# A change to a kernel

A Trainium2 kernel in raw Bass. Each change is traced through the code before it is run; then its result is given, and at the end why.

## The inputs

From the reference program:

~~~python
kernel_name = 'mk_conv_seq_d1_conv_nchw256_r4_849ad8'
_drawn_inputs = setup_inputs
def setup_inputs(seed: int=0):
    np.random.seed(seed)
    _w = jnp.asarray
    def _rec_inputs():
        import jax
        import jax.numpy as jnp
        _gk = jax.random.key(seed)
        x = -0.0003957 + 1 * jax.random.normal(jax.random.fold_in(_gk, 1), (16, 64, 56, 56), jnp.float32)
        return x
    x = _rec_inputs()
    def _L0_conv_setup():
        import jax, jax.numpy as jnp
        import numpy as np
        EPS = 1e-05
        CG_GROUPS = 4
        CG_ALPHA = 2.0
        def conv3x3(x, w, stride=1):
            return jax.lax.conv_general_dilated(x, w, window_strides=(stride, stride), padding=((1, 1), (1, 1)), dimension_numbers=('NCHW', 'OIHW', 'NCHW'))
        def qconv_cg(x, w, theta):
            cin = x.shape[1]
            base = cin // CG_GROUPS
            yp = conv3x3(x[:, :base], w[:, :base])
            yr = conv3x3(x[:, base:], w[:, base:])
            d = jax.nn.sigmoid(CG_ALPHA * (yp - theta[None, :, None, None]))
            return yp + d * yr
        def bn(x, gamma, beta, mean, var):
            inv = gamma * jax.lax.rsqrt(var + EPS)
            return x * inv[None, :, None, None] + (beta - mean * inv)[None, :, None, None]
        key = jax.random.key(seed)
        k0, k1, k2 = jax.random.split(key, 3)
        C = 64
        x = jax.random.normal(k0, (16, C, 56, 56), jnp.float32)
        scale = 1.0 / np.sqrt(C * 9)
        w_a = jax.random.normal(k1, (C, C, 3, 3), jnp.float32) * scale
        w_b = jax.random.normal(k2, (C, C, 3, 3), jnp.float32) * scale
        z = jnp.zeros((C,), jnp.float32)
        o = jnp.ones((C,), jnp.float32)
        return dict(x=x, w_a=w_a, theta_a=z, gamma_a=o, beta_a=z, mean_a=z, var_a=o, w_b=w_b, theta_b=z, gamma_b=o, beta_b=z, mean_b=z, var_b=o)
    _L0_conv_all = _L0_conv_setup()
    _L0_conv_in = {k: v for k, v in _L0_conv_all.items() if k in ('w_a', 'theta_a', 'gamma_a', 'beta_a', 'mean_a', 'var_a', 'w_b', 'theta_b', 'gamma_b', 'beta_b', 'mean_b', 'var_b')}
    del _L0_conv_all
    return {'x': x, 'L0_conv_w_a': _L0_conv_in['w_a'], 'L0_conv_theta_a': _L0_conv_in['theta_a'], 'L0_conv_gamma_a': _L0_conv_in['gamma_a'], 'L0_conv_beta_a': _L0_conv_in['beta_a'], 'L0_conv_mean_a': _L0_conv_in['mean_a'], 'L0_conv_var_a': _L0_conv_in['var_a'], 'L0_conv_w_b': _L0_conv_in['w_b'], 'L0_conv_theta_b': _L0_conv_in['theta_b'], 'L0_conv_gamma_b': _L0_conv_in['gamma_b'], 'L0_conv_beta_b': _L0_conv_in['beta_b'], 'L0_conv_mean_b': _L0_conv_in['mean_b'], 'L0_conv_var_b': _L0_conv_in['var_b']}
def setup_inputs(seed=0):
    import zlib
    import numpy as np
    out = dict(_drawn_inputs(seed))
    spreads = {'L0_conv_theta_a': (0.0, 0.428),
     'L0_conv_gamma_a': (1.0, 0.2),
     'L0_conv_beta_a': (0.0, 0.1),
     'L0_conv_mean_a': (0.0, 0.1),
     'L0_conv_var_a': (1.0, 0.2),
     'L0_conv_theta_b': (0.0, 0.352),
     'L0_conv_gamma_b': (1.0, 0.2),
     'L0_conv_beta_b': (0.0, 0.1),
     'L0_conv_mean_b': (0.0, 0.1),
     'L0_conv_var_b': (1.0, 0.2)}
    factors = {}
    for name, (base, spread) in spreads.items():
        noise = np.random.default_rng([zlib.crc32(name.encode()), seed]).standard_normal(out[name].shape)
        drawn = base * np.exp(spread * noise) if base else spread * noise
        out[name] = jnp.asarray(drawn.astype(out[name].dtype))
    for name, factor in factors.items():
        out[name] = (out[name] * factor).astype(out[name].dtype)
    return out
~~~

## The kernel

This version passes the check below.

~~~python
from contextlib import ExitStack
import concourse.bass as bass
from concourse import mybir
ALU = mybir.AluOpType
ACT = mybir.ActivationFunctionType
F32 = mybir.dt.float32
F32R = mybir.dt.float32r
P = 128
EPS = 1e-5
ALPHA = 2.0
GROUPS = 4
TAPS = 3
RING = 4
BANK = 512
def gated_conv_pair_kernel(nc, x, w_a, theta_a, gamma_a, beta_a, mean_a, var_a,
                           w_b, theta_b, gamma_b, beta_b, mean_b, var_b, out):
    B, C, H, W = x.shape
    assert 2 * C == P and H % 8 == 0
    BASE = C // GROUPS
    MID = 2 * BASE
    SLOTS = H // 2
    HALF = SLOTS // 2
    BLK = HALF // 2
    N = BLK * W
    PADW = W + 2
    assert N <= BANK and 4 * MID == P and 8 * BASE == P
    with ExitStack() as ctx:
        def sb(name, shape, dt=F32):
            return ctx.enter_context(nc.sbuf_tensor(name, shape, dt))
        def sem(name):
            return ctx.enter_context(nc.semaphore(name))
        x_pair = sb("x_pair", [P, RING * SLOTS * W])
        h_pair = sb("h_pair", [P, SLOTS, W])
        win_mid = [sb(f"win_mid{k}", [P, SLOTS, W]) for k in range(2)]
        win_be = [sb(f"win_be{k}", [P, SLOTS, W]) for k in range(2)]
        mid_hi = [sb(f"mid_hi{k}", [P, SLOTS, PADW], F32R) for k in range(2)]
        mid_lo = [sb(f"mid_lo{k}", [P, SLOTS, PADW], F32R) for k in range(2)]
        base_hl = [sb(f"base_hl{k}", [P, SLOTS, PADW], F32R) for k in range(2)]
        last_lh = [sb(f"last_lh{k}", [P, SLOTS, PADW], F32R) for k in range(2)]
        gate = sb("gate", [P, 2, 2, N])
        gated = sb("gated", [P, 2, 2, N])
        mixed = sb("mixed", [P, 2, 2, N])
        rows_out = sb("rows_out", [P, HALF, 2, W])
        w_nat = [sb(f"w_nat{k}", [C, C, TAPS, TAPS]) for k in range(2)]
        SECTIONS = ((BASE, MID), (0, BASE), (C - BASE, BASE))
        w_pad = [[sb(f"w_pad{k}_{t}", [C, TAPS, TAPS + 2, n]) for t, (c0, n) in enumerate(SECTIONS)]
                 for k in range(2)]
        w_hi = [[sb(f"w_hi{k}_{t}", [P, TAPS, P], F32R) for t in range(3)] for k in range(2)]
        w_lo = [[sb(f"w_lo{k}_{t}", [P, TAPS, P], F32R) for t in range(3)] for k in range(2)]
        ident = sb("ident", [C, C])
        prm_rows = sb("prm_rows", [10, P])
        prm = sb("prm", [P, 2, 5])
        veps = sb("veps", [P, 2])
        rvar = sb("rvar", [P, 2])
        rstd0 = sb("rstd0", [P, 2])
        sq = sb("sq", [P, 2])
        corr = sb("corr", [P, 2])
        rstd = sb("rstd", [P, 2])
        inv = sb("inv", [P, 2])
        mi = sb("mi", [P, 2])
        shift = sb("shift", [P, 2])
        gate_bias = sb("gate_bias", [P, 2])
        psum = ctx.enter_context(nc.psum_tensor("acc", [P, 8, BANK], F32))
        w_landed = [sem(f"w_landed{c}") for c in "ab"]
        prm_landed = sem("prm_landed")
        ident_ready = sem("ident_ready")
        wpad_ready = sem("wpad_ready")
        wt_ready = sem("wt_ready")
        whi_ready = sem("whi_ready")
        wlo_ready = sem("wlo_ready")
        prmdup_ready = sem("prmdup_ready")
        prmT_ready = sem("prmT_ready")
        rvar_ready = sem("rvar_ready")
        rstd0_ready = sem("rstd0_ready")
        prm_chain = sem("prm_chain")
        consts_ready = sem("consts_ready")
        rows_zero = sem("rows_zero")
        cols_zero = sem("cols_zero")
        x_landed = sem("x_landed")
        pool_base_landed = sem("pool_base_landed")
        x_early = [sem(f"x_early{i}") for i in range(2)]
        mid_landed = [sem(f"mid_landed{t}") for t in range(2)]
        base_landed = [sem(f"base_landed{t}") for t in range(2)]
        last_landed = [sem(f"last_landed{t}") for t in range(2)]
        hi_ready = [sem(f"hi_ready{c}") for c in "ab"]
        lo_ready = [sem(f"lo_ready{c}") for c in "ab"]
        yp_ready = [sem(f"yp_ready{c}") for c in "ab"]
        yr_ready = [sem(f"yr_ready{c}") for c in "ab"]
        gate_ready = [sem(f"gate_ready{c}") for c in "ab"]
        gated_ready = [sem(f"gated_ready{c}") for c in "ab"]
        mixed_ready = [sem(f"mixed_ready{c}") for c in "ab"]
        resid_ready = sem("resid_ready")
        h_ready = sem("h_ready")
        out_ready = sem("out_ready")
        out_stored = [sem(f"out_stored{g}") for g in range(2)]
        def halves(i, g):
            return 2 * i + g + 1
        SPLITS = 3
        def splits(i, g, n=SPLITS):
            return 2 * SPLITS * i + SPLITS * g + n
        WIN_DMAS = 4
        def tile_set(k, i):
            turned = isinstance(i, int) and i == (0, B - 1)[k]
            return k if turned else 1 - k
        def landed(k, i, dmas):
            turned = isinstance(i, int) and i == (0, B - 1)[k]
            users = ((1, B)[k] if turned else (i, i + 2)[k])
            return 16 * dmas * users
        def user_before(k, i, inner):
            if not on(i, inner, 1, B - 1 + (k == 0)):
                return None if k == 0 else (0, i)
            return None if k == 0 and not on(i, inner, 2, B) else (k, i - 1)
        def x_at(i):
            start = (i % RING) * (SLOTS * W)
            return x_pair[:, bass.ds(start, SLOTS * W)]
        def weight_parts(t):
            U, L = slice(P // 2, P), slice(0, P // 2)
            return ((slice(0, P), slice(0, P)),) if t == 0 else ((L, L), (U, L))
        def half_slots(g):
            return slice(g * HALF, (g + 1) * HALF)
        def banks(g, kind):
            b = 4 * g + 2 * kind
            return psum[:, b:b + 2, 0:N]
        FIRST, LAST = 0, B + 1
        def steps(eng, body):
            body(0)
            body(1)
            with eng.Fori(2, B - 2) as i:
                body(i, True)
            for i in range(B - 2, B + 2):
                body(i)
        def on(i, inner, low, high):
            return inner or low <= i < high
        def load_windows(eng, k, i, take, row_dims=False, parts=("base", "last", "mid")):
            t = tile_set(k, i)
            for part in parts:
                dst, p0, n, c0, landed_in = {
                    "base": (win_be[t], 0, BASE, 0,
                             pool_base_landed if eng is nc.gpsimd else base_landed[t]),
                    "mid": (win_mid[t], 0, MID, BASE, mid_landed[t]),
                    "last": (win_be[t], P // 2, BASE, C - BASE, last_landed[t])}[part]
                for r in range(4):
                    q = (r + 1) % 2
                    off = (r - 1 - q) // 2
                    lo, hi = max(0, -off), min(SLOTS, SLOTS - off)
                    to = dst[p0 + r * n:p0 + (r + 1) * n, lo:hi, :]
                    eng.dma_start(to if row_dims else to.rearrange("c s w -> c (s w)"),
                                  take(q, c0, n, lo + off, hi + off)).then_inc(landed_in, 16)
        def windows_from(pair):
            return lambda q, c0, n, s0, s1: pair[q * C + c0:q * C + c0 + n, s0 * W:s1 * W]
        def wait_windows_split(eng, k, i, inner):
            before = user_before(k, i, inner)
            if before:
                eng.wait_ge(hi_ready[before[0]], splits(before[1], 1))
                eng.wait_ge(lo_ready[before[0]], splits(before[1], 1))
        def pool_helps(i):
            return isinstance(i, int) and i in (0, B - 1)
        h_flat = h_pair[:].rearrange("p s w -> p (s w)")
        block = ctx.enter_context(nc.Block())
        @block.sync
        def _(sp):
            x_rows = x.rearrange("b c (s q) w -> b q c s w", q=2)
            out_rows = out.rearrange("b c (g s) w -> b g c (s w)", g=2)
            def load_x(i, done=x_landed):
                for q in range(2):
                    dst = x_at(i)[q * C:(q + 1) * C, :].rearrange("c (s w) -> c s w", w=W)
                    src = x_rows[bass.ds(i, 1), q].rearrange("b c s w -> (b c) s w")
                    sp.dma_start(dst, src).then_inc(done, 16)
            def store(i, g):
                sp.wait_ge(out_ready, 2 * halves(i, g))
                dst = out_rows[bass.ds(i, 1), g].rearrange("b c n -> (b c) n")
                sp.dma_start(dst, rows_out[g * C:(g + 1) * C].rearrange("c s q w -> c (s q w)")
                             ).then_inc(out_stored[g], 16)
            for k, w in enumerate((w_a, w_b)):
                sp.dma_start(w_nat[k][:].rearrange("o i a b -> o (i a b)"),
                             w.rearrange("o i a b -> o (i a b)")).then_inc(w_landed[k], 16)
            sp.wait_ge(rows_zero, 1)
            for i in range(2):
                load_windows(sp, 0, i,
                             lambda q, c0, n, s0, s1: x_rows[i, q, c0:c0 + n, s0:s1], True)
            load_x(2)
            def body(i, inner=False):
                if on(i, inner, 1, B - 1):
                    sp.wait_ge(x_landed, 32 * i)
                    wait_windows_split(sp, 0, i + 1, inner)
                    load_windows(sp, 0, i + 1, windows_from(x_at(i + 1)))
                if not inner and i == 1:
                    load_x(0, x_early[0])
                if on(i, inner, 2, B + 2):
                    store(i - 2, 1)
                if on(i, inner, 1, B - 2):
                    if on(i, inner, 2, B):
                        sp.wait_ge(resid_ready, halves(i - 2, 1))
                    load_x(i + 2)
                if on(i, inner, 0, B):
                    sp.wait_ge(h_ready, halves(i, 1))
                    wait_windows_split(sp, 1, i, inner)
                    load_windows(sp, 1, i, windows_from(h_flat),
                                 parts=("last", "mid") if pool_helps(i) else ("base", "last", "mid"))
                if not inner and i == 1:
                    load_x(1, x_early[1])
                if on(i, inner, 1, B + 1):
                    store(i - 1, 0)
            steps(sp, body)
            for g in range(2):
                sp.wait_ge(out_stored[g], 16 * B)
        @block.gpsimd
        def _(pool):
            nc.gpsimd.memset(ident[:], 0.0).then_inc(ident_ready, 1)
            pool.wait_ge(ident_ready, 1)
            nc.gpsimd.affine_select(out=ident[:], in_=ident[:], compare_op=ALU.not_equal, fill=1.0,
                                    base=0, pattern=[[-1, C]], channel_multiplier=1
                                    ).then_inc(ident_ready, 1)
            rows = [theta_a, gamma_a, beta_a, mean_a, var_a, theta_b, gamma_b, beta_b, mean_b, var_b]
            for n, v in enumerate(rows):
                pool.dma_start(prm_rows[n:n + 1, 0:C], v.rearrange("(a c) -> a c", a=1)
                               ).then_inc(prm_landed, 16)
            def body(i):
                pool.wait_ge(h_ready, halves(i, 1))
                wait_windows_split(pool, 1, i, False)
                load_windows(nc.gpsimd, 1, i, windows_from(h_flat), parts=("base",))
            body(0)
            body(B - 1)
        @block.tensor
        def _(pe):
            pe.wait_ge(ident_ready, 2)
            for k in range(2):
                for t, (c0, n) in enumerate(SECTIONS):
                    pe.wait_ge(wpad_ready, 2 * (3 * k + t + 1))
                    for dx in range(TAPS):
                        for q in range(2):
                            last = pe.transpose(
                                psum[0:4 * n, 4 * k + t, (2 * dx + q) * C:(2 * dx + q + 1) * C],
                                w_pad[k][t][:, dx, 1 - q:5 - q, :].rearrange("o r c -> o (r c)"),
                                ident[:])
                    last.then_inc(wt_ready, 1)
            pe.wait_ge(wlo_ready, 5)
            def conv(k, i, g):
                t = tile_set(k, i)
                U, L = slice(P // 2, P), slice(0, P // 2)
                def unit(kind, m, w, dx, rows, b, start=False, stop=False):
                    s0 = g * HALF + b * BLK
                    return pe.matmul(psum[:, 4 * g + 2 * kind + b, 0:N], w[rows, dx],
                                     m[rows, s0:s0 + BLK, dx:dx + W], start=start, stop=stop)
                pe.wait_ge(hi_ready[k], splits(i, g, 1))
                pe.wait_ge(lo_ready[k], splits(i, g, 1))
                for dx in range(TAPS):
                    for b in range(2):
                        unit(0, base_hl[t], w_hi[k][1], dx, slice(0, P), b, start=(dx == 0))
                pe.wait_ge(hi_ready[k], splits(i, g, 2))
                for dx in range(TAPS):
                    for b in range(2):
                        mm = unit(0, base_hl[t], w_lo[k][1], dx, L, b, stop=(dx == TAPS - 1))
                        unit(1, last_lh[t], w_lo[k][2], dx, U, b, start=(dx == 0))
                mm.then_inc(yp_ready[k], 1)
                pe.wait_ge(lo_ready[k], splits(i, g, 2))
                for dx in range(TAPS):
                    for b in range(2):
                        unit(1, last_lh[t], w_hi[k][2], dx, slice(0, P), b)
                pe.wait_ge(hi_ready[k], splits(i, g, 3))
                for w in (w_hi, w_lo):
                    for dx in range(TAPS):
                        for b in range(2):
                            unit(1, mid_hi[t], w[k][0], dx, slice(0, P), b)
                pe.wait_ge(lo_ready[k], splits(i, g, 3))
                for dx in range(TAPS):
                    for b in range(2):
                        mm = unit(1, mid_lo[t], w_hi[k][0], dx, slice(0, P), b, stop=(dx == TAPS - 1))
                mm.then_inc(yr_ready[k], 1)
                if isinstance(i, int) and (k, i, g) == (0, 0, 0):
                    pe.wait_ge(prmdup_ready, 1)
                    pe.transpose(psum[:, 7, 0:10], prm_rows[:, :], ident[0:10, 0:10]
                                 ).then_inc(prmT_ready, 1)
            def body(i, inner=False):
                for g in range(2):
                    if on(i, inner, 0, B):
                        if on(i, inner, 2, B):
                            pe.wait_ge(mixed_ready[1], halves(i - 2, g))
                        elif i == 1:
                            pe.wait_ge(mixed_ready[0], halves(0, g))
                        conv(0, i, g)
                        if not inner and i == 0 and g == 0:
                            pe.wait_ge(wlo_ready, 10)
                            pe.wait_ge(rvar_ready, 1)
                for g in range(2):
                    if on(i, inner, 1, B + 1):
                        if on(i, inner, 0, B):
                            pe.wait_ge(mixed_ready[0], halves(i, g))
                        else:
                            pe.wait_ge(mixed_ready[1], halves(i - 2, g))
                        conv(1, i - 1, g)
            steps(pe, body)
        @block.scalar
        def _(act):
            def weights_hi(k):
                for t in range(3):
                    act.wait_ge(wt_ready, 3 * k + t + 1)
                    for dst, src in weight_parts(t):
                        nc.scalar.activation(w_hi[k][t][dst].rearrange("p t m -> p (t m)"),
                                             psum[src, 4 * k + t, 0:TAPS * P], ACT.Copy
                                             ).then_inc(whi_ready, 1)
            def split_hi(k, i, g, inner, parts=range(SPLITS)):
                s = half_slots(g)
                U, L = slice(P // 2, P), slice(0, P // 2)
                t = tile_set(k, i)
                before = user_before(k, i, inner)
                if 0 in parts and before:
                    act.wait_ge(yr_ready[before[0]], halves(before[1], g))
                for n in parts:
                    if g == 0 and n == 0:
                        act.wait_ge(base_landed[t], landed(k, i, WIN_DMAS) - (64 if k else 0))
                        if k == 1 and pool_helps(i):
                            act.wait_ge(pool_base_landed, 64 if i == 0 else 128)
                    if g == 0 and n == 2:
                        act.wait_ge(mid_landed[t], landed(k, i, WIN_DMAS))
                    if g == 0 and n == 1:
                        act.wait_ge(last_landed[t], landed(k, i, WIN_DMAS))
                    dst, src = ((base_hl[t][L], win_be[t][L]), (last_lh[t][U], win_be[t][U]),
                                (mid_hi[t][:], win_mid[t][:]))[n]
                    nc.scalar.activation(dst[:, s, 1:1 + W], src[:, s, :], ACT.Copy
                                         ).then_inc(hi_ready[k], 1)
            def open_gate(k, i, g):
                act.wait_ge(yp_ready[k], halves(i, g))
                nc.scalar.activation(gate[:, g], banks(g, 0), ACT.Sigmoid, scale=ALPHA,
                                     bias=gate_bias[:, k:k + 1]).then_inc(gate_ready[k], 1)
            def norm_h(i, g, inner):
                act.wait_ge(mixed_ready[0], halves(i, g))
                if on(i, inner, 1, B):
                    act.wait_ge(mid_landed[tile_set(1, i - 1)], landed(1, i - 1, WIN_DMAS))
                    act.wait_ge(last_landed[tile_set(1, i - 1)], landed(1, i - 1, WIN_DMAS))
                    act.wait_ge(base_landed[tile_set(1, i - 1)], landed(1, i - 1, WIN_DMAS) - 64)
                    if not inner and i == 1:
                        act.wait_ge(pool_base_landed, 64)
                nc.scalar.activation(h_pair[:, half_slots(g), :].rearrange("p (b s) w -> p b (s w)", b=2),
                                     mixed[:, g], ACT.Relu, scale=inv[:, 0:1],
                                     bias=shift[:, 0:1]).then_inc(h_ready, 1)
            def finish(i, g, inner):
                act.wait_ge(resid_ready, halves(i, g))
                if on(i, inner, 1, B):
                    act.wait_ge(out_stored[g], 16 * i)
                for q in range(2):
                    nc.scalar.activation(
                        rows_out[g * C:(g + 1) * C, :, q, :],
                        gated[q * C:(q + 1) * C, g].rearrange("c b (s w) -> c (b s) w", w=W),
                        ACT.Relu, bias=shift[q * C:(q + 1) * C, 1:2]).then_inc(out_ready, 1)
            weights_hi(0)
            act.wait_ge(cols_zero, 1)
            split_hi(0, 0, 0, False)
            weights_hi(1)
            split_hi(0, 0, 1, False)
            act.wait_ge(rvar_ready, 2)
            nc.scalar.activation(rstd0[:], rvar[:], ACT.Sqrt).then_inc(rstd0_ready, 1)
            act.wait_ge(consts_ready, 1)
            def body(i, inner=False):
                a, b = on(i, inner, 0, B), on(i, inner, 1, B + 1)
                if not inner and i == 0:
                    for g in range(2):
                        open_gate(0, 0, g)
                        split_hi(0, 1, g, False)
                        norm_h(0, g, False)
                    return
                for g in range(2):
                    nxt = (1, i - 1, g) if b and (inner or i < B or g) else None
                    if nxt:
                        split_hi(*nxt, inner)
                    if a:
                        open_gate(0, i, g)
                    if g == 0 and on(i, inner, 2, B + 2):
                        finish(i - 2, 1, inner)
                    if g == 1 and a:
                        norm_h(i, 0, inner)
                for g in range(2):
                    nxt = (0, i + 1, g) if on(i, inner, 1, B - 1) else None
                    if nxt:
                        split_hi(*nxt, inner)
                    if b:
                        open_gate(1, i - 1, g)
                    if g == 0 and a:
                        norm_h(i, 1, inner)
                    if g == 1 and b:
                        finish(i - 1, 0, inner)
                if not inner and i == B - 1:
                    split_hi(1, i, 0, False)
            steps(act, body)
        @block.vector
        def _(dve):
            for k in range(2):
                for t in (win_mid[k], win_be[k]):
                    for s in (0, SLOTS - 1):
                        last = nc.vector.memset(t[:, s, :], 0.0)
            last.then_inc(rows_zero, 1)
            for k in range(2):
                for t in (mid_hi[k], mid_lo[k], base_hl[k], last_lh[k]):
                    last = nc.vector.memset(t[:, :, 0:PADW:PADW - 1].bitcast(F32), 0.0)
            last.then_inc(cols_zero, 1)
            for k in range(2):
                dve.wait_ge(w_landed[k], 16)
                for t, (c0, n) in enumerate(SECTIONS):
                    nc.vector.memset(w_pad[k][t][:, :, 0:5:4, :], 0.0).then_inc(wpad_ready, 1)
                    nc.vector.tensor_copy(w_pad[k][t][:, :, 1:4, :],
                                          w_nat[k][:, c0:c0 + n].rearrange("o i a b -> o b a i")
                                          ).then_inc(wpad_ready, 1)
            def weights_lo(k):
                made = 0
                for t in range(3):
                    made += len(weight_parts(t))
                    dve.wait_ge(whi_ready, 5 * k + made)
                    for dst, src in weight_parts(t):
                        hi = w_hi[k][t][dst].rearrange("p t m -> p (t m)")
                        nc.vector.tensor_tensor(w_lo[k][t][dst].rearrange("p t m -> p (t m)"),
                                                psum[src, 4 * k + t, 0:TAPS * P], hi.bitcast(F32),
                                                ALU.subtract).then_inc(wlo_ready, 1)
            chain = [0]
            def link(ins):
                chain[0] += 1
                ins.then_inc(prm_chain, 1)
                dve.wait_ge(prm_chain, chain[0])
            def batch_norms():
                dve.wait_ge(prmT_ready, 1)
                nc.vector.tensor_copy(prm[:].rearrange("p k n -> p (k n)"), psum[:, 7, 0:10]
                                      ).then_inc(rvar_ready, 1)
                dve.wait_ge(rvar_ready, 1)
                theta, gamma, beta, mean, var = (prm[:, :, n] for n in range(5))
                link(nc.vector.tensor_scalar(veps[:], var, EPS, None, ALU.add))
                nc.vector.reciprocal(rvar[:], veps[:]).then_inc(rvar_ready, 1)
                dve.wait_ge(rstd0_ready, 1)
                link(nc.vector.tensor_tensor(sq[:], rstd0[:], rstd0[:], ALU.mult))
                link(nc.vector.tensor_tensor(corr[:], sq[:], veps[:], ALU.mult))
                link(nc.vector.tensor_scalar(corr[:], corr[:], -0.5, 1.5, ALU.mult, ALU.add))
                link(nc.vector.tensor_tensor(rstd[:], rstd0[:], corr[:], ALU.mult))
                link(nc.vector.tensor_tensor(inv[:], gamma, rstd[:], ALU.mult))
                link(nc.vector.tensor_tensor(mi[:], mean, inv[:], ALU.mult))
                link(nc.vector.tensor_tensor(shift[:], beta, mi[:], ALU.subtract))
                nc.vector.tensor_scalar(gate_bias[:], theta, -ALPHA, None, ALU.mult
                                        ).then_inc(consts_ready, 1)
            def split_lo(k, i, g):
                s = half_slots(g)
                t = tile_set(k, i)
                mid, be = win_mid[t], win_be[t]
                U, L = slice(P // 2, P), slice(0, P // 2)
                for n, dst, src, hi in ((1, base_hl[t][U], be[L], base_hl[t][L]),
                                        (2, last_lh[t][L], be[U], last_lh[t][U]),
                                        (3, mid_lo[t][:], mid[:], mid_hi[t][:])):
                    dve.wait_ge(hi_ready[k], splits(i, g, n))
                    nc.vector.tensor_tensor(dst[:, s, 1:1 + W], src[:, s, :],
                                            hi[:, s, 1:1 + W].bitcast(F32), ALU.subtract
                                            ).then_inc(lo_ready[k], 1)
            def mix(k, i, g, inner):
                dve.wait_ge(gate_ready[k], halves(i, g))
                dve.wait_ge(yr_ready[k], halves(i, g))
                if k == 0:
                    if on(i, inner, 2, B):
                        dve.wait_ge(out_ready, 2 * halves(i - 2, g))
                else:
                    if on(i, False, B - 1, B) and not inner:
                        dve.wait_ge(out_ready, 2 * halves(i - 1, g))
                nc.vector.tensor_tensor(gated[:, g], gate[:, g], banks(g, 1), ALU.mult
                                        ).then_inc(gated_ready[k], 1)
                dve.wait_ge(gated_ready[k], halves(i, g))
                if k == 1:
                    dve.wait_ge(h_ready, halves(i + 1, g) if (inner or i + 1 < B) else 2 * B)
                nc.vector.tensor_tensor(mixed[:, g], gated[:, g], banks(g, 0), ALU.add
                                        ).then_inc(mixed_ready[k], 1)
                if k == 1:
                    if isinstance(i, int) and i == 0:
                        dve.wait_ge(x_early[0], 32)
                    dve.wait_ge(mixed_ready[1], halves(i, g))
                    xs = x_at(i).rearrange("p (g b n) -> p g b n", g=2, b=2)[:, g]
                    nc.vector.scalar_tensor_tensor(gated[:, g], mixed[:, g], inv[:, 1:2], xs,
                                                   ALU.mult, ALU.add).then_inc(resid_ready, 1)
            weights_lo(0)
            dve.wait_ge(cols_zero, 1)
            split_lo(0, 0, 0)
            dve.wait_ge(prm_landed, 160)
            nc.vector.tensor_copy(prm_rows[:, C:P], prm_rows[:, 0:C]).then_inc(prmdup_ready, 1)
            weights_lo(1)
            split_lo(0, 0, 1)
            batch_norms()
            def body(i, inner=False):
                a, b = on(i, inner, 0, B), on(i, inner, 1, B + 1)
                if not inner and i == 0:
                    for g in range(2):
                        mix(0, 0, g, False)
                        split_lo(0, 1, g)
                    return
                for g in range(2):
                    if g == 0 and on(i, inner, 2, B + 2):
                        mix(1, i - 2, 1, inner)
                    if g == 1 and a:
                        mix(0, i, 0, inner)
                    if b and (inner or i < B or g):
                        split_lo(1, i - 1, g)
                for g in range(2):
                    if g == 0 and a:
                        mix(0, i, 1, inner)
                    if g == 1 and b:
                        mix(1, i - 1, 0, inner)
                    if on(i, inner, 1, B - 1):
                        split_lo(0, i + 1, g)
                if not inner and i == B - 1:
                    split_lo(1, i, 0)
            steps(dve, body)
_PARAMS = [f"L0_conv_{n}_{c}" for c in "ab" for n in ("w", "theta", "gamma", "beta", "mean", "var")]
_INS = ["x"] + _PARAMS
def kernel(**inputs):
    import numpy as _np
    import concourse.bacc as _bacc
    from concourse import mybir as _mybir
    from concourse.bass_utils import run_bass_kernel_spmd as _run
    nc = _bacc.Bacc("TRN2", target_bir_lowering=False, num_devices=1)
    arrays, args = {}, []
    for name in _INS:
        a = _np.ascontiguousarray(inputs[name])
        arrays[f"in_{name}_dram"] = a
        args.append(nc.dram_tensor(f"in_{name}_dram", a.shape, _mybir.dt.from_np(a.dtype), kind="ExternalInput").ap())
    shape = inputs["x"].shape
    args.append(nc.dram_tensor("out_0_dram", shape, _mybir.dt.from_np(_np.dtype("float32")), kind="ExternalOutput").ap())
    gated_conv_pair_kernel(nc, *args)
    r = _run(nc, [arrays], core_ids=[0])
    return r.results[0]["out_0_dram"]
~~~

## The check

Each version is built for the chip and then run in the instruction-level simulator with its race detector on. The run must end, and the outputs must be finite and agree with the reference within bounds. A version can fail by a data race, a semaphore race, a deadlock, NaN or inf, wrong values, a read of memory that it has not written, or a refusal by the build. The simulator fills memory that was never written with NaN and refuses most reads of bytes that still belong to an earlier tile.

## Change 1, to the kernel above

~~~diff
--- before.py
+++ after.py
@@ -84,6 +84,7 @@
         last_landed = [sem(f"last_landed{t}") for t in range(2)]
         hi_ready = [sem(f"hi_ready{c}") for c in "ab"]
         lo_ready = [sem(f"lo_ready{c}") for c in "ab"]
+        turn_done = [sem(f"turn_done{c}") for c in "ab"]
         yp_ready = [sem(f"yp_ready{c}") for c in "ab"]
         yr_ready = [sem(f"yr_ready{c}") for c in "ab"]
         gate_ready = [sem(f"gate_ready{c}") for c in "ab"]
@@ -237,7 +238,7 @@
             pe.wait_ge(wlo_ready, 5)
             def conv(k, i, g):
                 t = tile_set(k, i)
-                U, L = slice(P // 2, P), slice(0, P // 2)
+                quarter = [slice(r * (P // 4), (r + 1) * (P // 4)) for r in range(4)]
                 def unit(kind, m, w, dx, rows, b, start=False, stop=False):
                     s0 = g * HALF + b * BLK
                     return pe.matmul(psum[:, 4 * g + 2 * kind + b, 0:N], w[rows, dx],
@@ -248,10 +249,16 @@
                     for b in range(2):
                         unit(0, base_hl[t], w_hi[k][1], dx, slice(0, P), b, start=(dx == 0))
                 pe.wait_ge(hi_ready[k], splits(i, g, 2))
-                for dx in range(TAPS):
-                    for b in range(2):
-                        mm = unit(0, base_hl[t], w_lo[k][1], dx, L, b, stop=(dx == TAPS - 1))
-                        unit(1, last_lh[t], w_lo[k][2], dx, U, b, start=(dx == 0))
+                for b in range(2):
+                    for dx in range(TAPS):
+                        first, end = dx == 0 and b == 0, dx == TAPS - 1 and b == 1
+                        unit(0, base_hl[t], w_lo[k][1], dx, quarter[0], b, stop=end)
+                        mm = unit(0, base_hl[t], w_lo[k][1], dx, quarter[1], 1 - b, stop=end)
+                        unit(1, last_lh[t], w_lo[k][2], dx, quarter[2], b, start=first)
+                        other = unit(1, last_lh[t], w_lo[k][2], dx, quarter[3], 1 - b, start=first)
+                    if b == 0:
+                        other.then_inc(turn_done[k], 1)
+                        pe.wait_ge(turn_done[k], halves(i, g))
                 mm.then_inc(yp_ready[k], 1)
                 pe.wait_ge(lo_ready[k], splits(i, g, 2))
                 for dx in range(TAPS):
~~~

### Trace

1. Hunks in order.
 - Hunk 1 adds semaphores `turn_done[a]`, `turn_done[b]`.
 - Hunk 2 replaces `U`, `L` in `conv` with four 32-row slices `quarter[0..3]`.
 - Hunk 3 turns the 64-row matmuls of the second stage into 32-row ones on `base_hl`/`w_lo[k][1]` (kind 0) and `last_lh`/`w_lo[k][2]` (kind 1). It makes `b` the outer loop, crosses banks with `1 - b`, changes start and stop, and adds an increment and a PE wait after turn `b == 0`.

2. Names. Are `U` and `L` still used in `conv`? The first stage uses `slice(0, P)`, as do the later three. Only the replaced loop used `L` and `U`. `other` is bound in the `dx` loop before `other.then_inc`, and `mm` before `mm.then_inc(yp_ready[k], 1)`. Names are sound. The semaphore list grows by two from about fifty, against the 256 on the core, of which some are reserved.

3. Sizes: H = W = 56, SLOTS 28, HALF 14, BLK 7, N 392, which is 1568 bytes and fits one 2 KiB bank. A unit has stationary `w[rows, dx]` of [32,128] and moving [32,7,56]. The row slices start at 0, 32, 64, 96. The Trainium skill's page "TensorE: Matmul & The Clock Gate" gives exactly these starts as row-tile positions and K=32 tiles as a supported packing. The output starts at PSUM partition 0 with M = 128. The operands stay float32r, with both slices of a pair starting at the same partition. The skill states no float32r limit on 32-row tiles.

4. Is the sum still complete? Take g = 0, kind 0, banks 0 and 1.
 - Turn b=0: quarter 0 goes to bank 0, quarter 1 to bank 1, for dx 0,1,2.
 - Turn b=1: quarter 0 goes to bank 1, quarter 1 to bank 0.
 Bank 0 receives rows 0:32 and 32:64, and so does bank 1, three taps each. The moving rows come from the same argument as the bank (`s0 = g * HALF + b * BLK`), so with `1 - b` the image rows follow the bank: bank 1 always sees s0 = 7. Kind 1, banks 2 and 3, is the same with rows 64:96 and 96:128. Nothing is missing or doubled.

5. Start flags. Kind 0 is opened in both banks by the preceding `start=(dx == 0)` stage, and the new units have no start. Kind 1: `first` holds only for b=0, dx=0. There quarter 2 starts bank 2 and quarter 3 starts bank 3, each the first write to its bank in this conv. Would a second start wipe a bank in turn 1, b=1 dx=0? `b == 0` in `first` is false, so those units accumulate on bits set in all 128 partitions and 392 columns. The four kinds of later full-row units carry no start either. For stops, b=1 dx=2 stops bank 1 through quarter 0 and bank 0 through quarter 1, the last unit for each. Kind 1 stops in the final `mid_lo` stage.

6. Row tiles and banks. The page "PSUM — Partial Sum Buffer" says two TensorE writes from different row tiles of one tiling mode into one bank × quadrant raise a collision, so queue order alone does not suffice. In turn 0 the owners are q0:0, q1:1, q2:2, q3:3. The next dx repeats the same owners, so every bank has a single row tile. In turn 1 they are q0:1, q1:0, q2:3, q3:2, so every bank changes owner. Can turn 1's first q0 write to bank 1 overlap turn 0's last q1 write to bank 1? Turn 0's last instruction is q3 at dx=2, which carries the increment; PE then executes `pe.wait_ge(turn_done[k], halves(i, g))`. Matmuls complete in program order, concurrent row tiles included, so q0, q1 and q2 of turn 0 have finished when that increment arrives. The increment sits on the matmul itself, not a nop.

7. Edges of the stage. Before it, full-row units wrote banks 0 and 1 last; q0 and q1 run in another tiling mode (32 rows against 128), so they are not row tiles of one mode beside it. Bank 1's last full unit is followed by q0 to bank 0 and q1 to bank 1, both inside its rows. After it, the full-row `last_lh` units write banks 2 and 3 and again cover rows of q2 and q3. The passing code had the same full-to-partial transitions with 64 rows; here as there the reason is the change of tiling mode.

8. Values of the new semaphore. Each `conv` call adds one to `turn_done[k]`. For k=0: i=0 g=0 waits for 1, g=1 for 2, i=1 for 3 and 4; in the Fori at i=7, 15 and 16; at i=15, 31 and 32. For k=1 the calls use `i - 1` from 0 to 15, again 1 to 32 in order. The wait value equals the increments issued up to that call exactly. Could another increment satisfy it early? Earlier calls sum to one less, so this call's increment is required; no clear exists. PE waits only for a matmul already issued before it, so no cycle arises.

9. `yp_ready` is now on quarter 1's last unit, bank 0, b=1 dx=2. ScalarE then reads `banks(g, 0)`, both banks. Is bank 1 finished? Its last writer is quarter 0 at the same dx, issued just before `mm`. It belongs to another row tile, yet completion is in program order, so the increment covers it. The units issued after `mm` are q2 and q3, to banks 2 and 3, not being read.

10. Input readiness. `base_hl` rows 0:64 need split 1, waited before the first stage. `last_lh` rows 64:128 need split 2; `pe.wait_ge(hi_ready[k], splits(i, g, 2))` still precedes the loop. `w_lo[k][2]` U rows come from the `(U, L)` weight part, covered by `wlo_ready` 5, and 10 for k=1. WAR on the input tiles rests on `yr_ready` and `yp_ready`. `split_hi` waits `yr_ready`, whose matmul comes last. `split_lo` follows its `hi_ready`.

11. Bank reuse is guarded by `mixed_ready` ahead of `conv`, unchanged. Reordering fp32 additions only changes rounding.

12. Weighing: no fault followed from any step. The riskiest access is turn 1's writes into banks just used by other row tiles, closed by `pe.wait_ge(turn_done[k], halves(i, g))`. A smaller risk is the `yp_ready` increment covering quarter 0's write to bank 1, closed by in-order matmul completion. The forecast is a pass.

Verdict before the run: it passes the check (chance of passing: 84 in 100).

### Result

The version passed the check. It also gave the right result on a Trainium2 chip.

## Why change 1 passed

A near version failed with a data race:

~~~text
PsumBankConflict: PSUM bank conflict (core 0): PE WRITE(acc) and the earlier PE WRITE(acc) both use PSUM bank 1, partitions 0-31, and nothing orders them: the earlier instruction is PE instruction #44 and engine PE is only synchronized with PE instructions through #18. PSUM collision: two Tensor Engine matmuls from different row tiles (stationary operands at SBUF partitions 32 and 0, tiling mode 32x128) write the same PSUM bank quadrant (partitions 0-127 and 0-127) without ordering. The PE array runs different row tiles of one tiling mode concurrently; on trn2 this is NRT error 1004 (PSUM_COLLISION) at 4 or more fp32 columns per matmul and silently wrong sums at 1-2 columns.
[cut]
~~~

From that version to this one:

~~~diff
--- before.py
+++ after.py
@@ -85,4 +85,5 @@
         hi_ready = [sem(f"hi_ready{c}") for c in "ab"]
         lo_ready = [sem(f"lo_ready{c}") for c in "ab"]
+        turn_done = [sem(f"turn_done{c}") for c in "ab"]
         yp_ready = [sem(f"yp_ready{c}") for c in "ab"]
         yr_ready = [sem(f"yr_ready{c}") for c in "ab"]
@@ -249,11 +250,14 @@
                         unit(0, base_hl[t], w_hi[k][1], dx, slice(0, P), b, start=(dx == 0))
                 pe.wait_ge(hi_ready[k], splits(i, g, 2))
-                for dx in range(TAPS):
-                    for b in range(2):
-                        end = dx == TAPS - 1 and b == 1
+                for b in range(2):
+                    for dx in range(TAPS):
+                        first, end = dx == 0 and b == 0, dx == TAPS - 1 and b == 1
                         unit(0, base_hl[t], w_lo[k][1], dx, quarter[0], b, stop=end)
                         mm = unit(0, base_hl[t], w_lo[k][1], dx, quarter[1], 1 - b, stop=end)
-                        unit(1, last_lh[t], w_lo[k][2], dx, quarter[2], b, start=(dx == 0 and b == 0))
-                        unit(1, last_lh[t], w_lo[k][2], dx, quarter[3], 1 - b, start=(dx == 0 and b == 0))
+                        unit(1, last_lh[t], w_lo[k][2], dx, quarter[2], b, start=first)
+                        other = unit(1, last_lh[t], w_lo[k][2], dx, quarter[3], 1 - b, start=first)
+                    if b == 0:
+                        other.then_inc(turn_done[k], 1)
+                        pe.wait_ge(turn_done[k], halves(i, g))
                 mm.then_inc(yp_ready[k], 1)
                 pe.wait_ge(lo_ready[k], splits(i, g, 2))
~~~

The easiest place to break is the change of bank owner. With `g` = 0, the turn at `b` = 0 sends quarter 0 to bank 0 and quarter 1 to bank 1. The turn at `b` = 1 swaps them, and quarters 2 and 3 swap banks 2 and 3 likewise.

The PSUM skill page and the message state the rule: matmuls from different row tiles of one tiling mode that write one bank quadrant must be ordered, and queue order is not enough. The printed line `pe.wait_ge(turn_done[k], halves(i, g))` orders them. It waits on the increment of turn 0's last matmul, `other`. The TensorE page says matmuls complete in program order, so all of turn 0 is done. Making `b` the outer loop keeps one owner per bank within a turn, so one wait per `conv` call suffices.

The near version alternated `b` inside `dx` with no wait. Its message names bank 1 and row tiles at partitions 32 and 0, with earlier instruction #44. The likely pair is quarter 1 at `b` = 0 and quarter 0 at `b` = 1, both on bank 1.

The original kernel needed no wait: its `L` rows wrote only kind 0 banks and its `U` rows only kind 1 banks.

The trace in hindsight. The forecast was right. Step 6 decided it: it named the swap of owners in every bank and closed it with the increment on `other` and the PE wait. Step 8's values recount correctly: 1 and 2, 15 and 16, 31 and 32.

Step 10 is false in part: "WAR on the input tiles rests on `yr_ready` and `yp_ready`". Only `open_gate` waits on `yp_ready`. The split tiles are protected by the `yr_ready` wait in `split_hi`, which `split_lo` inherits through `hi_ready`.

The passes settle the open doubts of step 3 on float32r with 32-row tiles, of step 7 on full-row neighbours, and of step 9 on one `yp_ready` increment covering quarter 0.

To carry over. When matmuls are cut into smaller row tiles, list which tile writes each PSUM bank in issue order. At every change of owner between different row tiles of one tiling mode, look for a PE wait or an explicit drain that covers the earlier owner's last write.
